# A change to a kernel

A Trainium2 kernel in raw Bass. Each change is traced through the code before it is run; then its result is given, and at the end why.

## The inputs

From the reference program:

~~~python
kernel_name = 'mk_seq_postln_d2_jaxref_r8_37ae21'
~~~

The reference program's inputs, by name, type and shape:

~~~text
L0_attn_x: float32 [4, 1024, 128]
L0_attn_t: float32 [512, 128]
L0_ffn_w_shared_in: float32 [128, 256]
L0_ffn_w_shared_out: float32 [128, 128]
L0_ffn_w1_shared: float32 [128, 256]
L0_ffn_w2: float32 [8, 128, 128]
L0_ffn_w_gate: float32 [128, 8]
L0_ffn_gate_bias: float32 [8]
L1_attn_phazor: float32 [128, 2]
L1_attn_phazor_init: float32 [128, 2]
L1_attn_last_conv_re: float32 [128]
L1_attn_last_conv_im: float32 [128]
L1_ffn_w_shared_in: float32 [128, 256]
L1_ffn_w_shared_out: float32 [128, 128]
L1_ffn_w1_shared: float32 [128, 256]
L1_ffn_w2: float32 [8, 128, 128]
L1_ffn_w_gate: float32 [128, 8]
L1_ffn_gate_bias: float32 [8]
~~~

## The kernel

This version passes the check below. Parts that the changes do not touch are left out, as marked.

~~~python
import numpy as np
import concourse.bass as bass
from concourse import mybir
from contextlib import ExitStack
F32 = mybir.dt.float32
ALU = mybir.AluOpType
ACT = mybir.ActivationFunctionType
AX = mybir.AxisListType
ADD, SUB, MUL = ALU.add, ALU.subtract, ALU.mult
P = 128
BATCH, TIME = 4, 1024
TAPS = 512
CHUNKS = TIME // P
WIDE = BATCH * P
HALF = WIDE // 2
GROUP = 512
TILES = GROUP // P
EXPERTS = 8
HALF_EXPERTS = EXPERTS // 2
EPS = 1e-5
FFT = 1536
BLOCKS = 6
ORDER = [3, 1, 5, 2, 4, 0]
ROOT = float(np.sqrt(3.0) / 2)
ROOT_P = float(1.0 / np.sqrt(P))
GROUPS = 2 * BATCH
UNITS = 2 * GROUPS
ROUTES = 2 * BATCH
NT = 2 * TILES
LAST = UNITS - 1
PARTS = 2
PART_TILES = TILES // PARTS
LOGITS = NT * EXPERTS
STRIP = 32
STRIPS = P // STRIP
STRIP_TOKENS = NT * P // STRIPS
DOUBLINGS = 10
SMALL_TABLES = 3
# ... lines 39 to 67 left out
def constants():
    return {
# ... lines 70 to 73 left out
        "rank": np.tile(np.arange(EXPERTS, 0, -1, dtype=np.float32), (P, 1, 1)),
    }
FWD = ["d06", "d24", "s15", "H", "re3", "V3", "d15", "A", "D", "B", "C", "re1", "re5", "V1", "V5",
       "E", "F", "G", "Em", "Ep", "Fm", "Fp", "V2", "V4", "re2", "re4", "k0", "k6"]
T_DVE = ["delta", "re3", "V3", "A", "C", "re1", "re5", "V1", "V5", "Em", "Ep", "Fm", "Fp", "re2", "re4",
         "k0", "k6"]
INV = ["a", "rm", "cc", "sm", "aR", "t2", "r", "g", "v", "uu", "p", "m", "gv", "s", "um",
       "e", "o", "ep", "t1", "q", "y3", "y0", "y6", "f", "qr", "qm", "w", "y1", "y5", "y7", "y2", "y4"]
U_READY = {1: "V1", 5: "V5", 3: "V3", 2: "re2", 4: "re4", 0: "k6"}
ROUTES_OF = [(0, 1), (2,), (3,), (4,), (5,), (6,), (7,)]
ROUTE_OF = {batch: r for r, batches in enumerate(ROUTES_OF) for batch in batches}
GATE_STEPS = 16
def gate_steps(r):
    return GATE_STEPS * r + (2 if r else 0)
PAIRS = [(0, 6), (2, 2), (1, 4), (3, 4)]
T_READY = {1: "V1", 5: "V5", 3: "V3", 2: "re2", 4: "re4", 0: "k6"}
def after(steps, name):
    return steps.index(name) + 1
TURNS = [(kind, half, i) for half in range(2) for kind in "fi" for i in range(BLOCKS)]
ROUTE_SLOT = {1: 1, 3: 2, 5: 3, 7: 4, 9: 5, 11: 6}
TURN_SLOT = {1: (4, 5), 2: (6, 7)}
# ... lines 95 to 104 left out
CH_TURN = {key: i for i, key in enumerate(channel_turns())}
def build(nc, d, out):
    ctx = ExitStack()
    with ctx:
        def sb(name, shape, dt=F32):
            return ctx.enter_context(nc.sbuf_tensor(name, shape, dt))
        def sem(name):
            return ctx.enter_context(nc.semaphore(name))
        xy = sb("xy", [P, CHUNKS, WIDE])
        y_all = xy[:].rearrange("p n (b c) -> p n b c", b=BATCH)
        def home(n, first=0, count=TILES):
            at = n % 2 * TILES + first
            return y_all[:, at:at + count, n % GROUPS // 2, :]
        first = sb("first", [P, 10240])
        second = sb("second", [P, 12288])
        third = sb("third", [P, 8704])
        def blocks(ap, n, size):
            return [ap[:, i * size:(i + 1) * size] for i in range(n)]
# ... lines 123 to 154 left out
        xT = [sb(f"xT{k}", [P, GROUP]) for k in range(GROUPS)]
        shifted, expo, key, pick = (sb(n, [P, 2 * NT, EXPERTS]) for n in ("shifted", "expo", "key", "pick"))
        gate = sb("gate", [P, 4, EXPERTS, TILES])
        gateT = [sb(f"gateT{i}", [4 * EXPERTS * TILES, P]) for i in range(2)]
        peak, total, rtotal, top, peak2, top2 = (sb(n, [P, 2 * NT]) for n in ("peak", "total", "rtotal", "top", "peak2", "top2"))
        junk = [xT[4 + e // 3][:, e % 3 * P:(e % 3 + 1) * P] for e in range(1 + EXPERTS)]
        ssq, ve, rs = ([sb(f"{n}{i}", [P, TILES]) for i in range(2)] for n in ("ssq", "ve", "rs"))
        ssq3, ve3, rs3 = ([sb(f"{n}{i}", [P, TILES]) for i in range(2)] for n in ("ssq3_", "ve3_", "rs3_"))
        stats1, sums1 = sb("stats1", [P, BATCH * NT, 6]), sb("sums1", [P, BATCH * NT, 2])
        nm1, dm1, qm1, se1, ve1, rs1, sh1 = (sb(n, [P, BATCH, NT])
                                             for n in ("nm1_", "dm1_", "qm1_", "se1_", "ve1_", "rs1_", "sh1_"))
        eps = sb("eps", [P, NT])
        half_neg, half_pos = sb("half_neg", [P, NT]), sb("half_pos", [P, 1])
        euler = sb("euler", [P, 1])
        phazor, phazor_init, last = sb("phazor", [P, 2]), sb("phazor_init", [P, 2]), sb("last", [P, 2])
# ... lines 170 to 174 left out
        ps = [ctx.enter_context(nc.psum_tensor(f"ps{i}", [P, GROUP], F32)) for i in range(8)]
# ... lines 176 to 183 left out
        def r_logit(r):
            return r_turned[r].rearrange("p (h j s) -> p j h s", h=2, j=STRIPS)[:, :, :, 0:EXPERTS]
        r_key, r_rest = route_ps[:, 0:2 * LOGITS], route_ps[:, 2 * LOGITS:4 * LOGITS]
        r_gateT = route_ps[:, 4 * LOGITS:4 * LOGITS + P]
        gates = nc.dram_tensor("gates", (ROUTES, 2 * EXPERTS * TILES, P), F32).ap()
# ... lines 189 to 197 left out
        products, spectra, z_block, z_kept = sem("products"), sem("spectra"), sem("z_block"), sem("z_kept")
        dve_inv = [sem(f"dve_inv{h}") for h in range(2)]
        pool_col, pool_tab, act_tab = sem("pool_col"), sem("pool_tab"), sem("act_tab")
        dve_ln1, pool_ln1, normed1 = sem("dve_ln1"), sem("pool_ln1"), sem("normed1")
        mean_found, centred = sem("mean_found"), sem("centred")
        ch_ready, ch_copied = sem("ch_ready"), sem("ch_copied")
# ... lines 204 to 217 left out
        T_KEPT = 2 * (BLOCKS - 1) + 1
        def spectra_after(half, i):
            return 2 * ((BLOCKS - 1) * half + i + 1)
        def x_turn(n):
            return CH_TURN[(1, n) if n < GROUPS else (3, n - GROUPS)] + 1
        LN1_STEPS = NT + 6
        SMALL_STEPS = 2 + 4 * (DOUBLINGS - 1) + 6 * SMALL_TABLES
        TABLE_STEPS = 2 * (DOUBLINGS - SMALL_TABLES) + 2
        block = ctx.enter_context(nc.Block())
        @block.sync
        def _(sp):
# ... lines 229 to 249 left out
            def write_gates(r):
                sp.wait_ge(gate_copied, r + 1)
                batches = ROUTES_OF[r]
                target = gates[batches[0]:batches[-1] + 1].rearrange("r a c -> (r a) c")
                sp.dma_start(target, gateT[r % 2][0:len(batches) * NT * EXPERTS]).then_inc(gate_written[r % 2], 16)
            def spread_part(n, r, g, part):
                first_row = (2 * g + part) * HALF_EXPERTS * TILES
# ... lines 257 to 293 left out
        def _(pe):
# ... lines 295 to 309 left out
            def bank_free(turn):
# ... lines 311 to 318 left out
                else:
                    pe.wait_ge(z_kept, 2 * (6 * half + i + 1))
            def transform_block(turn):
                kind, half, i = TURNS[turn]
                k = ORDER[i]
                bank_free(turn)
                if kind == "f":
                    pe.wait_ge(fwd_step[half], after(FWD, U_READY[k]))
                    matrix, source, done = fwd, u[half][k], x_block
                else:
                    if k:
                        pe.wait_ge(spectra, spectra_after(half, i))
                    else:
                        pe.wait_ge(products, 2 * (6 * half + i + 1))
                    matrix, source, done = inv, spec[half][k], z_block
                for o in range(2):
                    target = turn_ps[turn][:, o * HALF:(o + 1) * HALF]
                    if k == 0 and kind == "f":
                        last_ = mm(target, fwd[:, 0, 2 * o, :], source[o], start=True, stop=True)
                        continue
                    for q in range(2):
                        rows = prod[i % 2][q][:, o * HALF:(o + 1) * HALF] if k == 0 else source[q]
                        last_ = mm(target, matrix[:, k, 2 * o + q, :], rows, start=(q == 0), stop=(q == 1))
                last_.then_inc(done, 1)
            def channels(norm, k):
                turn = CH_TURN[(norm, k)]
                if norm == 1:
                    pe.wait_ge(normed1, k + 1)
                elif norm == 2:
                    pe.wait_ge(normed, k + 1)
                else:
                    pe.wait_ge(normed3, k + 1)
                if turn:
                    pe.wait_ge(ch_copied, turn)
                for t in range(TILES):
                    last_ = nc.tensor.transpose(to_ch[:, t * P:(t + 1) * P], home(k, t, 1).rearrange("p t c -> p (t c)"), ident[:])
                last_.then_inc(ch_ready, 1)
            def tokens3(m):
# ... lines 357 to 362 left out
                last_.then_inc(z_ready, 1)
            def logits(r):
                l = r // BATCH
                pe.wait_ge(ch_copied, x_turn(2 * r + 1))
                if r == 1:
                    pe.wait_ge(logits_kept, 1)
                elif r:
                    pe.wait_ge(gate_copied, ROUTE_OF[r])
                for j in range(STRIPS):
                    x = xT[2 * (r % BATCH) + j // 2]
                    last_ = mm(r_strips[STRIP * j:STRIP * (j + 1)], w_gate[l][:],
                               x[:, j % 2 * STRIP_TOKENS:(j % 2 + 1) * STRIP_TOKENS], start=True, stop=True)
                last_.then_inc(logits_done, 1)
            def turn_logits(r):
                pe.wait_ge(logits_kept, r + 1)
                for h in range(2):
                    last_ = nc.tensor.transpose(r_turned[r][:, h * P:(h + 1) * P], logit_rows[:, h * P:(h + 1) * P], ident[:])
                last_.then_inc(logits_turned, 1)
            def turn_gates(r):
                rows = len(ROUTES_OF[r]) * NT * EXPERTS
                pe.wait_ge(dve_gate, gate_steps(r + 1))
                nc.tensor.transpose(r_gateT[0:rows], gate[:].rearrange("p g e t -> p (g e t)")[:, 0:rows], ident[:]).then_inc(
                    gate_turned, 1)
            def hidden_shared(n):
                l, x = n // GROUPS, xT[n % GROUPS]
                pe.wait_ge(ch_copied, x_turn(n))
                if n == 0:
                    pe.wait_ge(z_kept, 12)
                else:
                    pe.wait_ge(silu_done, 2 * n)
                mm(gate_ps[:], w_sin[l][:, 0:P], x[:], start=True, stop=True).then_inc(gate_done, 1)
                if n:
                    pe.wait_ge(h_done, 2 * n - 1)
                mm(shared_ps[:], w_sin[l][:, P:2 * P], x[:], start=True, stop=True).then_inc(up_done, 1)
            def hidden_routed(n):
                l, x = n // GROUPS, xT[n % GROUPS]
                pe.wait_ge(silu_done, 2 * n + 1)
                mm(gate_ps[:], w_rin[l][:, 0:P], x[:], start=True, stop=True).then_inc(gate_done, 1)
                if n == 0:
                    pe.wait_ge(dve_gate, 4)
                if n == 1:
                    pe.wait_ge(h_done, 2)
                if n >= 2:
                    pe.wait_ge(scaled, EXPERTS * n)
                mm(routed_ps[:], w_rin[l][:, P:2 * P], x[:], start=True, stop=True).then_inc(up_done, 1)
            def tile_rows(target, n, t):
                l, at = n // GROUPS, slice(t * P, (t + 1) * P)
                mm(target[:, at], h_shared[n % 2][:, at], w_out[l][:, 0], start=True, stop=False)
                for e in range(EXPERTS):
                    if t == 0:
                        pe.wait_ge(scaled, EXPERTS * n + e + 1)
                    last_ = mm(target[:, at], hs[(EXPERTS * n + e) % 16][:, at], w_out[l][:, 1 + e], start=False,
                               stop=(e == EXPERTS - 1))
                return last_
            def experts(n, between):
                l = n // GROUPS
                pe.wait_ge(centred, (l + 1) * (1 + EXPERTS))
                if n >= 2:
                    pe.wait_ge(normed, n - 1)
                if n == 1:
                    pe.wait_ge(z_kept, 24)
                pe.wait_ge(h_done, 2 * n + 1)
                for t in range(TILES):
                    last_ = tile_rows(y_ps[n % 2], n, t)
                    if t == TILES - 1:
                        last_.then_inc(y_ready, 1)
                    for act_between in between.get(t, ()):
                        act_between()
            def last_experts():
                pe.wait_ge(normed, LAST - 1)
                pe.wait_ge(normed3, GROUPS)
                pe.wait_ge(h_done, 2 * LAST + 1)
                for part in range(PARTS):
                    for t in range(part * PART_TILES, (part + 1) * PART_TILES):
                        last_ = tile_rows(last_y[part], LAST, t)
                    last_.then_inc(y_ready, 1)
            def slot(n):
                if 2 <= n + 1 < UNITS:
                    hidden_shared(n + 1)
                if 0 <= n - 2 < GROUPS:
                    channels(2, n - 2)
                if n - 1 in ROUTE_SLOT:
                    turn_logits(ROUTES_OF[ROUTE_SLOT[n - 1]][0])
                if 2 <= n + 1 < UNITS:
                    hidden_routed(n + 1)
                if 0 <= n - 4 < GROUPS:
                    channels(3, n - 4)
                between = {t: [] for t in range(TILES)}
                if 0 <= n - 3 < GROUPS:
                    between[0].append(lambda: tokens3(n - 3))
                if n - 1 in ROUTE_SLOT:
                    between[1].append(lambda: turn_gates(ROUTE_SLOT[n - 1]))
                if n in TURN_SLOT:
                    between[2].append(lambda: channels(1, TURN_SLOT[n][0]))
                    between[3].append(lambda: channels(1, TURN_SLOT[n][1]))
                if n in ROUTE_SLOT:
                    between[3].append(lambda: logits(ROUTES_OF[ROUTE_SLOT[n]][0]))
                if n == LAST:
                    last_experts()
                else:
                    experts(n, between)
            def keep_running(count):
                for _ in range(count):
                    mm(to_ch[:, 0:HALF], idle_rows[:, 0:P], idle_rows, start=True, stop=True)
            pe.wait_ge(rows_set, 1)
            keep_running(8)
            pe.wait_ge(fwd_loaded[0], 16)
            filter_block(0)
            filter_block(1)
            pe.wait_ge(fwd_loaded[1], 16)
            filter_block(2)
            for turn in range(3):
                transform_block(turn)
            filter_block(3)
            pe.wait_ge(fwd_loaded[2], 16)
            filter_block(4)
            filter_block(5)
            for turn in range(3, 6):
                transform_block(turn)
            pe.wait_ge(inv_loaded, 16)
            for turn in range(6, 13):
                transform_block(turn)
            pe.wait_ge(const_loaded, 16 * 3)
            pe.wait_ge(weights_loaded[0], 16 * (5 + STRIPS))
            channels(1, 0)
            transform_block(13)
            channels(1, 1)
            transform_block(14)
            channels(1, 2)
            logits(0)
            channels(1, 3)
            turn_logits(0)
            logits(1)
            hidden_shared(0)
            turn_logits(1)
            transform_block(15)
            transform_block(16)
            hidden_routed(0)
            transform_block(17)
            turn_gates(0)
            transform_block(18)
            hidden_shared(1)
            transform_block(19)
            hidden_routed(1)
            for turn in range(20, 24):
                transform_block(turn)
            pe.wait_ge(weights_loaded[1], 16 * (5 + STRIPS))
            for n in range(UNITS):
                slot(n)
        @block.scalar
        def _(act):
            run = nc.scalar.activation
            act.dma_start(fwd[:, 1:4:2], d["fwd"][:, 1:4:2]).then_inc(fwd_loaded[0], 16)
            for b in (1, 3):
                for i, (n, step) in enumerate(PAIRS):
                    act.dma_start(y_all[:, n:n + step + 1:step, b], x_dram[:, n:n + step + 1:step, b]).then_inc(
                        x_loaded[b // 2][i], 16)
            act.dma_start(ident[:], d["ident"]).then_inc(const_loaded, 16)
            act.dma_start(centre[:], d["centre"]).then_inc(const_loaded, 16)
            act.dma_start(rank[:], d["rank"]).then_inc(const_loaded, 16)
            def keep_filter(i):
                k = ORDER[i]
                act.wait_ge(t_block, i + 1)
                if k == 0:
                    run(t_spec[:, 0:4], t_ps[i % 2][:].rearrange("p (a c) -> p a c", a=4), ACT.Copy).then_inc(t_kept, 1)
                    return
                at = 3 * k + 1
                run(t_spec[:, at:at + 2], t_ps[i % 2][:, 0:2 * P].rearrange("p (a c) -> p a c", a=2), ACT.Copy).then_inc(t_kept, 1)
                run(t_spec[:, at + 2], t_ps[i % 2][:, 0:P], ACT.Copy).then_inc(t_kept, 1)
            def keep_inverse(turn):
                _, half, i = TURNS[turn]
                act.wait_ge(z_block, 6 * half + i + 1)
                for o in range(2):
                    run(u[half][ORDER[i]][o], turn_ps[turn][:, o * HALF:(o + 1) * HALF], ACT.Copy).then_inc(z_kept, 1)
            def centre_weights(l):
                act.wait_ge(weights_loaded[l], 16 * (5 + STRIPS))
                for e in range(1 + EXPERTS):
                    run(junk[e], w_out[l][:, e], ACT.Copy, scale=-1.0 / P, accum_out=w_mean[l][:, e:e + 1]).then_inc(mean_found, 1)
                for e in range(1 + EXPERTS):
                    act.wait_ge(mean_found, l * (1 + EXPERTS) + e + 1)
                    run(w_out[l][:, e], w_out[l][:, e], ACT.Identity, bias=w_mean[l][:, e:e + 1]).then_inc(centred, 1)
            def normalise1(k):
                b, g = k // 2, k % 2
                act.wait_ge(pool_ln1, (b + 1) * 2)
                for t in range(TILES):
                    chunk = g * TILES + t
                    last_ = run(y_all[:, chunk, b, :], y_all[:, chunk, b, :], ACT.Identity,
                                bias=sh1[:, b, chunk:chunk + 1], scale=rs1[:, b, chunk:chunk + 1])
                last_.then_inc(normed1, 1)
            def copy_channels(norm, k):
                turn = CH_TURN[(norm, k)]
                act.wait_ge(ch_ready, turn + 1)
                if norm == 2:
                    if k >= 4:
                        act.wait_ge(driven, 2 * (k - 3))
                    target = x2T[k % 4]
                else:
                    if norm == 1 and k == GROUPS - 1:
                        act.wait_ge(scaled, EXPERTS)
                    target = xT[k][:]
                run(target, to_ch[:], ACT.Copy).then_inc(ch_copied, 1)
            def silu(n, kind):
                act.wait_ge(gate_done, 2 * n + kind + 1)
                if n:
                    act.wait_ge(h_done, 2 * n + kind - 1)
                run(sil[kind], gate_ps[:], ACT.Silu).then_inc(silu_done, 1)
            def keep_logits(r):
                act.wait_ge(logits_done, r + 1)
                if r == 1:
                    act.wait_ge(logits_turned, 1)
                run(logit_rows[:], r_strips, ACT.Identity, bias=bias[r // BATCH][:]).then_inc(logits_kept, 1)
            def exponentials(r):
                count = len(ROUTES_OF[r])
                act.wait_ge(dve_gate, gate_steps(r) + 2 * count)
                run(expo[:, 0:count * NT], shifted[:, 0:count * NT], ACT.Exp).then_inc(exp_done, 1)
            def copy_gates(r):
                act.wait_ge(gate_turned, r + 1)
                if r >= 2:
                    act.wait_ge(gate_written[r % 2], 16 * (r // 2))
                rows = len(ROUTES_OF[r]) * NT * EXPERTS
                run(gateT[r % 2][0:rows], r_gateT[0:rows], ACT.Copy).then_inc(gate_copied, 1)
            def tile(n, t):
                return home(n, t, 1).rearrange("p t c -> p (t c)")
            def squares(n):
                act.wait_ge(summed, n + 1)
                if n >= 2:
                    act.wait_ge(pool_ve, n - 1)
                for t in range(TILES):
                    last_ = run(tile(n, t), y_ps[n % 2][:, t * P:(t + 1) * P], ACT.Square, scale=ROOT_P,
                                accum_out=ssq[n % 2][:, t:t + 1])
# ... lines 593 to 605 left out
                last_.then_inc(squared, 1)
            def last_normalise(part):
                act.wait_ge(pool_rs, LAST + part + 1)
                for t in range(part * PART_TILES, (part + 1) * PART_TILES):
                    last_ = run(tile(LAST, t), last_y[part][:, t * P:(t + 1) * P], ACT.Copy, scale=rs[LAST % 2][:, t:t + 1])
                last_.then_inc(normed, 1)
            def squares3(m):
                act.wait_ge(z_added, m + 1)
                if m >= 2:
                    act.wait_ge(pool_ve3, m - 1)
                for t in range(TILES):
                    last_ = run(tile(m, t), to_tok3[:, t * P:(t + 1) * P], ACT.Square, scale=ROOT_P,
                                accum_out=ssq3[m % 2][:, t:t + 1])
                last_.then_inc(squared3, 1)
            def normalise3(m):
                act.wait_ge(pool_rs3, m + 1)
                for t in range(TILES):
                    last_ = run(tile(m, t), to_tok3[:, t * P:(t + 1) * P], ACT.Copy, scale=rs3[m % 2][:, t:t + 1])
                last_.then_inc(normed3, 1)
            def table_products(j):
                n, im = 1 << j, powers[:, j, 1:2]
                act.wait_ge(pool_tab, SMALL_STEPS)
                if j > SMALL_TABLES:
                    act.wait_ge(dve_tab, 2 * (j - SMALL_TABLES))
                run(cosT[:, n:2 * n], sinT[:, 0:n], ACT.Copy, scale=im).then_inc(act_tab, 1)
                run(sinT[:, n:2 * n], cosT[:, 0:n], ACT.Copy, scale=im).then_inc(act_tab, 1)
            def factor_products():
                act.wait_ge(dve_tab, TABLE_STEPS - 2)
                run(in_re, sinT[:], ACT.Copy, scale=phazor_init[:, 1:2]).then_inc(act_tab, 1)
                run(in_im, sinT[:], ACT.Copy, scale=phazor_init[:, 0:1]).then_inc(act_tab, 1)
            def slot(n):
                if n - 1 in ROUTE_SLOT:
                    keep_logits(ROUTES_OF[ROUTE_SLOT[n - 1]][0])
                if 2 <= n + 1 < UNITS:
                    silu(n + 1, 0)
                if 0 <= n - 2 < GROUPS:
                    copy_channels(2, n - 2)
                if 2 <= n + 1 < UNITS:
                    silu(n + 1, 1)
                if n - 1 in ROUTE_SLOT:
                    exponentials(ROUTE_SLOT[n - 1])
                if 0 <= n - 4 < GROUPS:
                    copy_channels(3, n - 4)
                if n:
                    squares(n - 1)
                if n == 1:
                    table_products(9)
                if n in TURN_SLOT:
                    normalise1(TURN_SLOT[n][0])
                if n:
                    normalise(n - 1)
                if n - 1 in ROUTE_SLOT:
                    copy_gates(ROUTE_SLOT[n - 1])
                if n == 1:
                    factor_products()
                if n in TURN_SLOT:
                    copy_channels(1, TURN_SLOT[n][0])
                    normalise1(TURN_SLOT[n][1])
                if 0 <= n - 3 < GROUPS:
                    squares3(n - 3)
                if n in TURN_SLOT:
                    copy_channels(1, TURN_SLOT[n][1])
                if 0 <= n - 3 < GROUPS:
                    normalise3(n - 3)
            for i in range(BLOCKS):
                keep_filter(i)
            centre_weights(0)
            for turn in range(6, 12):
                keep_inverse(turn)
            centre_weights(1)
            normalise1(0)
            normalise1(1)
            copy_channels(1, 0)
            normalise1(2)
            copy_channels(1, 1)
            normalise1(3)
            copy_channels(1, 2)
            keep_logits(0)
            copy_channels(1, 3)
            keep_logits(1)
            table_products(3)
            exponentials(0)
            silu(0, 0)
            silu(0, 1)
            copy_gates(0)
            table_products(4)
            keep_inverse(18)
            silu(1, 0)
            keep_inverse(19)
            table_products(5)
            silu(1, 1)
            keep_inverse(20)
            table_products(6)
            keep_inverse(21)
            table_products(7)
            keep_inverse(22)
            keep_inverse(23)
            table_products(8)
            for n in range(UNITS):
                slot(n)
            for part in range(PARTS):
                last_squares(part)
            for part in range(PARTS):
                last_normalise(part)
        @block.gpsimd
        def _(pool):
            tt, ts_ = nc.gpsimd.tensor_tensor, nc.gpsimd.tensor_scalar
            pool.dma_start(phazor[:], d["L1_attn_phazor"]).then_inc(param_loaded, 16)
            pool.dma_start(phazor_init[:], d["L1_attn_phazor_init"]).then_inc(param_loaded, 16)
            pool.dma_start(last[:, 0:1], d["L1_attn_last_conv_re"].rearrange("(p o) -> p o", o=1)).then_inc(param_loaded, 16)
            pool.dma_start(last[:, 1:2], d["L1_attn_last_conv_im"].rearrange("(p o) -> p o", o=1)).then_inc(param_loaded, 16)
            for l in range(2):
                nc.gpsimd.memset(w_gate[l][:], 0.0).then_inc(padded, 1)
                nc.gpsimd.memset(bias[l][:], 0.0).then_inc(padded, 1)
            nc.gpsimd.memset(half_neg[:], -0.5).then_inc(set_up, 1)
            nc.gpsimd.memset(eps[:], EPS).then_inc(set_up, 1)
            nc.gpsimd.memset(half_pos[:], 0.5).then_inc(set_up, 1)
            nc.gpsimd.memset(euler[:], float(np.e)).then_inc(set_up, 1)
            nc.gpsimd.memset(cosT[:, 0:1], 1.0).then_inc(pool_tab, 1)
            nc.gpsimd.memset(sinT[:, 0:1], 0.0).then_inc(pool_tab, 1)
            zr, zi = powers[:, :, 0], powers[:, :, 1]
            def decay():
                pool.wait_ge(param_loaded, 16 * 4)
                pool.wait_ge(set_up, 4)
                tt(col[:, 0:2], phazor[:], phazor[:], MUL).then_inc(pool_col, 1)
                pool.wait_ge(pool_col, 1)
                tt(col[:, 2:3], col[:, 0:1], col[:, 1:2], ADD).then_inc(pool_col, 1)
                pool.wait_ge(pool_col, 2)
                tt(col[:, 3:4], col[:, 2:3], half_pos[:, 0:1], ALU.pow).then_inc(pool_col, 1)
                tt(col[:, 4:5], col[:, 2:3], half_neg[:, 0:1], ALU.pow).then_inc(pool_col, 1)
                pool.wait_ge(pool_col, 4)
                ts_(powers[:, 0, 0:2], phazor[:], col[:, 4:5], None, MUL).then_inc(pool_col, 1)
                ts_(col[:, 5:6], col[:, 3:4], -1.0, None, MUL).then_inc(pool_col, 1)
                pool.wait_ge(pool_col, 6)
                tt(col[:, 6:7], euler[:, 0:1], col[:, 5:6], ALU.pow).then_inc(pool_col, 1)
                pool.wait_ge(pool_col, 7)
            def square_power(j):
                pool.wait_ge(pool_tab, 2 + 4 * j)
                re, im = zr[:, j:j + 1], zi[:, j:j + 1]
                tt(powers[:, j, 2:3], re, re, MUL).then_inc(pool_tab, 1)
                tt(powers[:, j, 3:4], im, im, MUL).then_inc(pool_tab, 1)
                ts_(powers[:, j + 1, 1:2], re, im, 2.0, MUL, MUL).then_inc(pool_tab, 1)
                pool.wait_ge(pool_tab, 2 + 4 * j + 3)
                tt(zr[:, j + 1:j + 2], powers[:, j, 2:3], powers[:, j, 3:4], SUB).then_inc(pool_tab, 1)
            def small_table(j):
                n, re, im = 1 << j, zr[:, j:j + 1], zi[:, j:j + 1]
                done = 2 + 4 * (DOUBLINGS - 1) + 6 * j
                pool.wait_ge(pool_tab, done)
                ts_(cosT[:, n:2 * n], cosT[:, 0:n], re, None, MUL).then_inc(pool_tab, 1)
                ts_(small_tmp[:, 0:n], sinT[:, 0:n], im, None, MUL).then_inc(pool_tab, 1)
                ts_(sinT[:, n:2 * n], cosT[:, 0:n], im, None, MUL).then_inc(pool_tab, 1)
                ts_(small_tmp[:, 8:8 + n], sinT[:, 0:n], re, None, MUL).then_inc(pool_tab, 1)
                pool.wait_ge(pool_tab, done + 4)
                tt(cosT[:, n:2 * n], cosT[:, n:2 * n], small_tmp[:, 0:n], SUB).then_inc(pool_tab, 1)
                tt(sinT[:, n:2 * n], sinT[:, n:2 * n], small_tmp[:, 8:8 + n], ADD).then_inc(pool_tab, 1)
            def first_state():
                re, im = zr[:, 0:1], zi[:, 0:1]
                tt(col[:, 8:9], last[:, 1:2], im, MUL).then_inc(pool_col, 1)
                tt(col[:, 9:10], last[:, 1:2], re, MUL).then_inc(pool_col, 1)
                tt(col[:, 12:13], last[:, 0:1], re, MUL).then_inc(pool_col, 1)
                tt(col[:, 13:14], last[:, 0:1], im, MUL).then_inc(pool_col, 1)
                pool.wait_ge(pool_col, 11)
                tt(col[:, 10:11], col[:, 12:13], col[:, 8:9], SUB).then_inc(pool_col, 1)
                tt(col[:, 11:12], col[:, 13:14], col[:, 9:10], ADD).then_inc(pool_col, 1)
            def product_sums(half, i):
                k, turn = ORDER[i], 6 * half + i
                pool.wait_ge(products, 2 * (turn + 1))
                p0, p1 = prod[turn % 2]
                tt(spec[half][k][0], p0[:, 0:HALF], p0[:, HALF:2 * HALF], SUB).then_inc(spectra, 1)
                tt(spec[half][k][1], p1[:, 0:HALF], p1[:, HALF:2 * HALF], ADD).then_inc(spectra, 1)
            def scale_shift1(b):
                pool.wait_ge(dve_ln1, (b + 1) * LN1_STEPS)
                tt(rs1[:, b], ve1[:, b], half_neg[:], ALU.pow).then_inc(pool_ln1, 1)
                pool.wait_ge(pool_ln1, b * 2 + 1)
                tt(sh1[:, b], nm1[:, b], rs1[:, b], MUL).then_inc(pool_ln1, 1)
            def root(n):
                pool.wait_ge(squared, n + 1)
                tt(ve[n % 2][:], ssq[n % 2][:], eps[:, 0:TILES], ADD).then_inc(pool_ve, 1)
                pool.wait_ge(pool_ve, n + 1)
                if n >= 2:
                    pool.wait_ge(normed, n - 1)
                tt(rs[n % 2][:], ve[n % 2][:], half_neg[:, 0:TILES], ALU.pow).then_inc(pool_rs, 1)
# ... lines 788 to 820 left out
            def slot(n):
                if n in (1, 2):
                    scale_shift1(n + 1)
                if n:
                    root(n - 1)
                if 0 <= n - 2 < GROUPS:
                    drive_state(n - 2)
                if 0 <= n - 3 < GROUPS:
                    root3(n - 3)
                if 0 <= n - 2 < GROUPS:
                    turn_state(n - 2)
# ... lines 832 to 853 left out
        def _(dve):
            tt, ts_, stt = nc.vector.tensor_tensor, nc.vector.tensor_scalar, nc.vector.scalar_tensor_tensor
            def filter_sums(piece):
                t = [t_in[:, n, :] for n in range(4)]
                A, C, Em, Ep = (t_w[:, i, :] for i in range(4))
                U = [[t_u[:, k, i, :] for i in range(2)] for k in range(BLOCKS)]
# ... lines 860 to 874 left out
                if piece == 2:
# ... lines 876 to 883 left out
                    tt(U[0][1], Em, U[4][1], SUB).then_inc(dve_t, 1)
            def forward_transform(half, piece):
                step = fwd_step[half]
                D, E, Em, Ep, Fm, Fp, d06, d24, s15, d15, A, B, F, G, H, C = work[half]
                x = [xy[:, n, half * HALF:(half + 1) * HALF] for n in range(CHUNKS)]
                v = u[half]
                def have(pair):
                    dve.wait_ge(x_loaded[half][pair], 16 * 2)
                def own(name):
                    dve.wait_ge(step, after(FWD, name))
                if piece == 0:
                    have(0)
                    tt(d06, x[0], x[6], SUB).then_inc(step, 1)
                    have(1)
                    tt(d24, x[2], x[4], SUB).then_inc(step, 1)
                    have(2)
                    tt(s15, x[1], x[5], ADD).then_inc(step, 1)
                    have(3)
                    own("s15")
                    tt(H, s15, x[7], SUB).then_inc(step, 1)
                    tt(v[3][0], d06, d24, SUB).then_inc(step, 1)
                    own("H")
                    tt(v[3][1], H, x[3], SUB).then_inc(step, 1)
                if piece == 1:
                    tt(d15, x[1], x[5], SUB).then_inc(step, 1)
                    stt(A, d24, 0.5, d06, MUL, ADD).then_inc(step, 1)
                    tt(D, x[2], x[4], ADD).then_inc(step, 1)
                    own("A")
                    tt(B, d15, x[7], SUB).then_inc(step, 1)
                    stt(C, H, 0.5, x[3], MUL, ADD).then_inc(step, 1)
                    own("B")
                    stt(v[1][0], B, ROOT, A, MUL, ADD).then_inc(step, 1)
                    stt(v[5][0], B, -ROOT, A, MUL, ADD).then_inc(step, 1)
                    own("C")
                    stt(v[1][1], D, ROOT, C, MUL, ADD).then_inc(step, 1)
                    stt(v[5][1], D, -ROOT, C, MUL, ADD).then_inc(step, 1)
                if piece == 2:
                    tt(E, x[0], x[6], ADD).then_inc(step, 1)
                    tt(F, s15, x[7], ADD).then_inc(step, 1)
                    tt(G, d15, x[7], ADD).then_inc(step, 1)
                    own("F")
                    tt(Em, E, x[3], SUB).then_inc(step, 1)
                    tt(Ep, E, x[3], ADD).then_inc(step, 1)
                    tt(Fm, F, D, SUB).then_inc(step, 1)
                    tt(Fp, F, D, ADD).then_inc(step, 1)
                if piece == 3:
                    own("G")
                    tt(v[2][1], G, d24, ADD).then_inc(step, 1)
                    tt(v[4][1], G, d24, SUB).then_inc(step, 1)
                    own("Fp")
                    stt(v[2][0], Fm, 0.5, Em, MUL, ADD).then_inc(step, 1)
                    stt(v[4][0], Fp, -0.5, Ep, MUL, ADD).then_inc(step, 1)
                    tt(v[0][0], Ep, Fp, ADD).then_inc(step, 1)
                    tt(v[0][1], Em, Fm, SUB).then_inc(step, 1)
            def multiply_spectra(half, i):
                k, turn = ORDER[i], 6 * half + i
                bank = turn_ps[TURNS.index(("f", half, i))]
                if half == 0:
                    dve.wait_ge(t_kept, 2 * (i + 1) if k else T_KEPT)
                dve.wait_ge(x_block, turn + 1)
                if turn == BLOCKS + 1:
                    dve.wait_ge(z_block, BLOCKS)
                elif turn >= 2:
                    dve.wait_ge(spectra, spectra_after((turn - 2) // BLOCKS, (turn - 2) % BLOCKS))
                x = bank[:].rearrange("p (o b c) -> p o b c", o=2, b=2)
                for which in range(2):
                    at = 3 * k + 1 + which if k else 2 * which
                    t = t_spec[:, at:at + 2, :].unsqueeze(2).to_broadcast([P, 2, 2, P])
                    tt(prod[turn % 2][which].rearrange("p (o b c) -> p o b c", o=2, b=2), x, t, MUL).then_inc(products, 1)
            def inverse_transform(half, part):
                (R0, R6), (R1, S1), (R2, S2), (R3, S3), (R4, S4), (R5, S5) = u[half]
                a, rm, cc, sm, t2, r, g_, p, v, uu, gv, m, s_, um, aR, e = work[half]
                o, q, t1, ep, f, w = a, cc, rm, uu, g_, v
                qr, qm = a, rm
                y = [xy[:, n, half * HALF:(half + 1) * HALF] for n in range(CHUNKS)]
                kept, step = 12 * half, dve_inv[half]
                def own(name):
                    dve.wait_ge(step, after(INV, name))
                if part == 0:
                    dve.wait_ge(z_kept, kept + 6)
                    tt(a, R1, R5, ADD).then_inc(step, 1)
                    tt(rm, R1, R5, SUB).then_inc(step, 1)
                    tt(cc, S1, S5, ADD).then_inc(step, 1)
                    tt(sm, S1, S5, SUB).then_inc(step, 1)
                    own("cc")
                    tt(aR, a, R3, ADD).then_inc(step, 1)
                    tt(t2, cc, S3, SUB).then_inc(step, 1)
                    stt(r, cc, 0.5, S3, MUL, ADD).then_inc(step, 1)
                    stt(g_, a, 0.5, R3, MUL, SUB).then_inc(step, 1)
                    dve.wait_ge(z_kept, kept + 10)
                    tt(v, S2, S4, SUB).then_inc(step, 1)
                    tt(uu, S2, S4, ADD).then_inc(step, 1)
                    tt(p, R2, R4, ADD).then_inc(step, 1)
                    tt(m, R2, R4, SUB).then_inc(step, 1)
                    own("uu")
                    tt(gv, g_, v, ADD).then_inc(step, 1)
                    stt(s_, rm, ROOT, uu, MUL, ADD).then_inc(step, 1)
                    stt(um, rm, -ROOT, uu, MUL, ADD).then_inc(step, 1)
                if part == 1:
                    dve.wait_ge(z_kept, kept + 12)
                    own("um")
                    tt(e, R0, R6, ADD).then_inc(step, 1)
                    tt(o, R0, R6, SUB).then_inc(step, 1)
                    own("e")
                    tt(ep, e, p, ADD).then_inc(step, 1)
                    own("o")
                    tt(t1, o, m, SUB).then_inc(step, 1)
                    stt(q, m, 0.5, o, MUL, ADD).then_inc(step, 1)
                    own("t1")
                    tt(y[3], t1, t2, ADD).then_inc(step, 1)
                    tt(y[0], ep, aR, ADD).then_inc(step, 1)
                    tt(y[6], ep, aR, SUB).then_inc(step, 1)
                    stt(f, p, -0.5, e, MUL, ADD).then_inc(step, 1)
                if part == 2:
                    own("y3")
                    tt(qr, q, r, ADD).then_inc(step, 1)
                    tt(qm, q, r, SUB).then_inc(step, 1)
                    own("f")
                    stt(w, sm, ROOT, f, MUL, ADD).then_inc(step, 1)
                    own("qm")
                    tt(y[1], qr, s_, ADD).then_inc(step, 1)
                    tt(y[5], qr, s_, SUB).then_inc(step, 1)
                    tt(y[7], qm, um, ADD).then_inc(step, 1)
                    own("w")
                    tt(y[2], w, gv, ADD).then_inc(step, 1)
                    tt(y[4], w, gv, SUB).then_inc(step, 1)
            def moments1(b):
                stats, sums = stats1[:, b * NT:(b + 1) * NT], sums1[:, b * NT:(b + 1) * NT]
                dve.wait_ge(dve_inv[b // 2], len(INV))
                for n in range(NT):
                    nc.vector.bn_stats(stats[:, n, :], y_all[:, n, b, :]).then_inc(dve_ln1, 1)
                even, odd = stats[:, :, 1:3], stats[:, :, 4:6]
                done = b * LN1_STEPS + NT
                dve.wait_ge(dve_ln1, done)
                tt(sums, even, odd, ADD).then_inc(dve_ln1, 1)
                tt(dm1[:, b], even[:, :, 0], odd[:, :, 0], SUB).then_inc(dve_ln1, 1)
                dve.wait_ge(dve_ln1, done + 1)
                ts_(nm1[:, b], sums[:, :, 0], -0.5, None, MUL).then_inc(dve_ln1, 1)
                dve.wait_ge(dve_ln1, done + 2)
                stt(qm1[:, b], dm1[:, b], 0.25, dm1[:, b], MUL, MUL).then_inc(dve_ln1, 1)
                ts_(se1[:, b], sums[:, :, 1], 1.0 / P, EPS, MUL, ADD).then_inc(dve_ln1, 1)
                dve.wait_ge(dve_ln1, done + 5)
                tt(ve1[:, b], se1[:, b], qm1[:, b], ADD).then_inc(dve_ln1, 1)
            def best(target, source):
                nc.vector.tensor_reduce(target, source, AX.X, ALU.max).then_inc(dve_gate, 1)
            def route_first(r):
                batches = ROUTES_OF[r]
                done, count = gate_steps(r), len(batches) * NT
                def own(n):
                    dve.wait_ge(dve_gate, done + n)
                def all_(tile):
                    return tile[:, 0:count]
                def over_experts(ap):
                    return ap.unsqueeze(2).to_broadcast([P, count, EXPERTS])
                def strips(ap):
                    return ap.rearrange("p (j h) -> p j h", h=2)
                key_ = r_key.rearrange("p (a e) -> p a e", e=EXPERTS)[:, 0:count]
                dve.wait_ge(logits_turned, batches[-1] + 1)
                for i, b in enumerate(batches):
                    best(strips(peak[:, i * NT:(i + 1) * NT]), r_logit(b))
                own(len(batches))
                for i, b in enumerate(batches):
                    at = slice(i * NT, (i + 1) * NT)
                    tt(shifted[:, at].rearrange("p (j h) e -> p j h e", h=2), r_logit(b),
                       strips(peak[:, at]).unsqueeze(3).to_broadcast([P, STRIPS, 2, EXPERTS]), SUB).then_inc(dve_gate, 1)
                first_ = 2 * len(batches)
                own(first_)
                stt(key_, all_(shifted), 0.0, rank[:].to_broadcast([P, count, EXPERTS]), ALU.is_equal, MUL).then_inc(dve_gate, 1)
                own(first_ + 1)
                best(all_(top), key_)
                own(first_ + 2)
                tt(key_, key_, over_experts(all_(top)), ALU.is_equal).then_inc(dve_gate, 1)
            def route_second(r):
                batches = ROUTES_OF[r]
                done, count = gate_steps(r) + 2 * (len(batches) - 1), len(batches) * NT
                def own(n):
                    dve.wait_ge(dve_gate, done + n)
                def all_(tile):
                    return tile[:, 0:count]
                def over_experts(ap):
                    return ap.unsqueeze(2).to_broadcast([P, count, EXPERTS])
                key_, rest = (ap.rearrange("p (a e) -> p a e", e=EXPERTS)[:, 0:count] for ap in (r_key, r_rest))
                ranks = rank[:].to_broadcast([P, count, EXPERTS])
                dve.wait_ge(exp_done, r + 1)
                nc.vector.tensor_reduce(all_(total), all_(expo), AX.X, ADD).then_inc(dve_gate, 1)
                own(6)
                nc.vector.reciprocal(all_(rtotal), all_(total)).then_inc(dve_gate, 1)
                own(5)
                stt(rest, key_, -2.0, all_(expo), MUL, ADD).then_inc(dve_gate, 1)
                own(8)
                best(all_(peak2), rest)
                own(9)
                tt(all_(key), rest, over_experts(all_(peak2)), ALU.is_equal).then_inc(dve_gate, 1)
                own(10)
                tt(rest, ranks, all_(key), MUL).then_inc(dve_gate, 1)
                own(11)
                best(all_(top2), rest)
                own(12)
                tt(all_(pick), rest, over_experts(all_(top2)), ALU.is_equal).then_inc(dve_gate, 1)
                own(13)
                tt(key_, key_, all_(pick), ADD).then_inc(dve_gate, 1)
                own(14)
                tt(key_, key_, all_(expo), MUL).then_inc(dve_gate, 1)
                own(15)
                if r:
                    dve.wait_ge(gate_turned, r)
                groups = 2 * len(batches)
                tt(gate[:, 0:groups].rearrange("p g e t -> p g t e"), key_.rearrange("p (g t) e -> p g t e", t=TILES),
                   over_experts(all_(rtotal)).rearrange("p (g t) e -> p g t e", t=TILES), MUL).then_inc(dve_gate, 1)
            def hidden(n, kind):
                dve.wait_ge(up_done, 2 * n + kind + 1)
                dve.wait_ge(silu_done, 2 * n + kind + 1)
                if kind == 0:
                    target, up = h_shared[n % 2], shared_ps
                else:
                    target, up = (routed_ps if n else h_first)[:], routed_ps
                tt(target, up[:], sil[kind], MUL).then_inc(h_done, 1)
            def scale_rows(n, between):
                dve.wait_ge(h_done, 2 * n + 2)
                rows = routed_ps if n else h_first
                if n == 1:
                    dve.wait_ge(spectra, spectra_after(1, BLOCKS - 2))
                for e in range(EXPERTS):
                    if e % HALF_EXPERTS == 0:
                        dve.wait_ge(spread_done[n % 2][e // HALF_EXPERTS], 16 * (n // 2 + 1))
                    tt(hs[(EXPERTS * n + e) % 16], rows[:], wbc[n % 2][:, e], MUL).then_inc(scaled, 1)
                    if e in between:
                        between[e]()
            def tiles(ap):
                return ap.rearrange("p (t c) -> p t c", c=P)
            def add_input(n):
                dve.wait_ge(y_ready, n + 1)
                tt(tiles(y_ps[n % 2][:]), tiles(y_ps[n % 2][:]), home(n), ADD).then_inc(summed, 1)
            def last_input(part):
                y = tiles(last_y[part][:])[:, part * PART_TILES:(part + 1) * PART_TILES]
                dve.wait_ge(y_ready, LAST + part + 1)
                tt(y, y, home(LAST, part * PART_TILES, PART_TILES), ADD).then_inc(summed, 1)
            def add_tokens(m):
                dve.wait_ge(z_ready, m + 1)
                tt(tiles(to_tok3[:]), tiles(to_tok3[:]), home(m), ADD).then_inc(z_added, 1)
            def scan(m):
                lo, hi = m % 2 * GROUP, (m % 2 + 1) * GROUP
                dve.wait_ge(pool_col, 13)
                for part in range(2):
                    dve.wait_ge(driven, 2 * m + part + 1)
                    if m >= 2:
                        dve.wait_ge(turned, 2 * m - 3 + part)
                    if m % 2:
                        dve.wait_ge(scanned, 2 * m - 1 + part)
                    start = state[part][:, lo - 1:lo] if m % 2 else col[:, 10 + part:11 + part]
                    nc.vector.tensor_tensor_scan(state[part][:, lo:hi], col[:, 6:7].to_broadcast([P, GROUP]),
                                                 drive[part][m % 2], start, MUL, ADD).then_inc(scanned, 1)
            def table_sums(j):
                n, re, done = 1 << j, powers[:, j, 0:1], 2 * (j - SMALL_TABLES)
                dve.wait_ge(act_tab, done + 2)
                if done:
                    dve.wait_ge(dve_tab, done)
                stt(cosT[:, n:2 * n], cosT[:, 0:n], re, cosT[:, n:2 * n], MUL, SUB).then_inc(dve_tab, 1)
                stt(sinT[:, n:2 * n], sinT[:, 0:n], re, sinT[:, n:2 * n], MUL, ADD).then_inc(dve_tab, 1)
            def factor_sums():
                dve.wait_ge(act_tab, TABLE_STEPS)
                stt(in_re, cosT[:], phazor_init[:, 0:1], in_re, MUL, ADD).then_inc(dve_tab, 1)
                stt(in_im, cosT[:], phazor_init[:, 1:2], in_im, MUL, SUB).then_inc(dve_tab, 1)
            def slot(n):
                if n:
                    add_input(n - 1)
                if n == 1:
                    inverse_transform(1, 1)
                if n == 2:
                    moments1(3)
                if 2 <= n + 1 < UNITS:
                    hidden(n + 1, 0)
                if n - 1 in ROUTE_SLOT:
                    route_first(ROUTE_SLOT[n - 1])
                if 2 <= n + 1 < UNITS:
                    hidden(n + 1, 1)
                if n - 1 in ROUTE_SLOT:
                    route_second(ROUTE_SLOT[n - 1])
                between = {}
                if n == 1:
                    inverse_transform(1, 2)
                    moments1(2)
                    between[0] = lambda: table_sums(8)
                    between[4] = lambda: table_sums(9)
                if 0 <= n - 3 < GROUPS:
                    between[2 if n - 1 in ROUTE_SLOT else 7] = lambda: add_tokens(n - 3)
                if 2 <= n + 1 < UNITS:
                    scale_rows(n + 1, between)
                if n == 1:
                    factor_sums()
                if 0 <= n - 2 < GROUPS:
                    scan(n - 2)
            nc.vector.memset(idle_rows, 0.0).then_inc(rows_set, 1)
            filter_sums(0)
            filter_sums(1)
            forward_transform(0, 0)
            forward_transform(0, 1)
            filter_sums(2)
            forward_transform(0, 2)
            multiply_spectra(0, 0)
            forward_transform(0, 3)
            for i in range(1, 6):
                multiply_spectra(0, i)
            forward_transform(1, 0)
            for part in range(3):
                inverse_transform(0, part)
            moments1(0)
            moments1(1)
            multiply_spectra(1, 0)
            forward_transform(1, 1)
            multiply_spectra(1, 1)
            multiply_spectra(1, 2)
            forward_transform(1, 2)
            forward_transform(1, 3)
            route_first(0)
            multiply_spectra(1, 3)
            route_second(0)
            hidden(0, 0)
            hidden(0, 1)
            table_sums(3)
            multiply_spectra(1, 4)
            multiply_spectra(1, 5)
            table_sums(4)
            hidden(1, 0)
            hidden(1, 1)
            table_sums(5)
            scale_rows(0, {})
            table_sums(6)
            scale_rows(1, {})
            table_sums(7)
            inverse_transform(1, 0)
            for n in range(UNITS):
                slot(n)
            for part in range(PARTS):
                last_input(part)
INPUTS = ["L0_attn_x", "L0_attn_t", "L0_ffn_w_shared_in", "L0_ffn_w_shared_out", "L0_ffn_w1_shared", "L0_ffn_w2",
          "L0_ffn_w_gate", "L0_ffn_gate_bias", "L1_attn_phazor", "L1_attn_phazor_init", "L1_attn_last_conv_re",
          "L1_attn_last_conv_im", "L1_ffn_w_shared_in", "L1_ffn_w_shared_out", "L1_ffn_w1_shared", "L1_ffn_w2",
          "L1_ffn_w_gate", "L1_ffn_gate_bias"]
def kernel(**inputs):
    import concourse.bacc as bacc
    from concourse.bass_utils import run_bass_kernel_spmd
    nc = bacc.Bacc("TRN2", target_bir_lowering=False, num_devices=1)
    arrays, aps = {}, {}
    for name, value in [(n, inputs[n]) for n in INPUTS] + list(constants().items()):
        a = np.ascontiguousarray(value)
        arrays[f"in_{name}"] = a
        aps[name] = nc.dram_tensor(f"in_{name}", a.shape, mybir.dt.from_np(a.dtype), kind="ExternalInput").ap()
    out = nc.dram_tensor("out_0", (BATCH, TIME, P), F32, kind="ExternalOutput").ap()
    build(nc, aps, out)
    r = run_bass_kernel_spmd(nc, [arrays], core_ids=[0])
    return r.results[0]["out_0"]
~~~

## The check

Each version is built for the chip and then run in the instruction-level simulator with its race detector on. The run must end, and the outputs must be finite and agree with the reference within bounds. A version can fail by a data race, a semaphore race, a deadlock, NaN or inf, wrong values, a read of memory that it has not written, or a refusal by the build. The simulator fills memory that was never written with NaN and refuses most reads of bytes that still belong to an earlier tile.

## Change 1, to the kernel above

~~~diff
--- before.py
+++ after.py
@@ -484,27 +484,34 @@
                 transform_block(turn)
             pe.wait_ge(const_loaded, 16 * 3)
             pe.wait_ge(weights_loaded[0], 16 * (5 + STRIPS))
+            for count in (16, 20, 24, 28, 32):
+                pe.wait_ge(dve_inv[0], count)
+                keep_running(3)
+            for count in (NT, LN1_STEPS, LN1_STEPS + NT):
+                pe.wait_ge(dve_ln1, count)
+                keep_running(3)
             channels(1, 0)
+            channels(1, 1)
             transform_block(13)
-            channels(1, 1)
+            logits(0)
+            channels(1, 2)
             transform_block(14)
-            channels(1, 2)
-            logits(0)
+            turn_logits(0)
             channels(1, 3)
-            turn_logits(0)
+            hidden_shared(0)
             logits(1)
-            hidden_shared(0)
+            transform_block(15)
             turn_logits(1)
-            transform_block(15)
             transform_block(16)
             hidden_routed(0)
             transform_block(17)
+            transform_block(18)
             turn_gates(0)
-            transform_block(18)
             hidden_shared(1)
             transform_block(19)
+            transform_block(20)
             hidden_routed(1)
-            for turn in range(20, 24):
+            for turn in range(21, 24):
                 transform_block(turn)
             pe.wait_ge(weights_loaded[1], 16 * (5 + STRIPS))
             for n in range(UNITS):
@@ -1191,27 +1198,27 @@
             moments1(1)
             multiply_spectra(1, 0)
             forward_transform(1, 1)
+            forward_transform(1, 2)
             multiply_spectra(1, 1)
+            forward_transform(1, 3)
             multiply_spectra(1, 2)
-            forward_transform(1, 2)
-            forward_transform(1, 3)
             route_first(0)
             multiply_spectra(1, 3)
             route_second(0)
+            multiply_spectra(1, 4)
             hidden(0, 0)
             hidden(0, 1)
+            multiply_spectra(1, 5)
             table_sums(3)
-            multiply_spectra(1, 4)
-            multiply_spectra(1, 5)
-            table_sums(4)
             hidden(1, 0)
             hidden(1, 1)
+            table_sums(4)
+            scale_rows(0, {})
             table_sums(5)
-            scale_rows(0, {})
+            inverse_transform(1, 0)
             table_sums(6)
             scale_rows(1, {})
             table_sums(7)
-            inverse_transform(1, 0)
             for n in range(UNITS):
                 slot(n)
             for part in range(PARTS):
~~~

### Trace

1. The hunks, in order.
   - PE: adds waits on `dve_inv[0]` at 16..32 and on `dve_ln1` at 8, 14 and 22. Each is followed by `keep_running(3)`, which writes `to_ch` and reads `idle_rows`.
   - PE: reorders `channels(1, k)`, `logits`, `turn_logits`, `hidden_shared(0)` and transforms 13-20, touching their PSUM banks, `ch_ready`, `x_block`, `z_block` and `gate_done`.
   - DVE: `forward_transform(1, 2)` and `(1, 3)` move ahead of `multiply_spectra(1, 1)` and `(1, 2)`.
   - DVE: `multiply_spectra(1, 4)` and `(1, 5)` move around `hidden(0, *)`. `table_sums(4)` moves behind `hidden(1, 1)`, `table_sums(5)` behind `scale_rows(0)`, and `inverse_transform(1, 0)` ahead of `scale_rows(1)`.
   - The ACT, Pool and SP streams are unchanged.

2. Can the new PE waits be met? `INV` has 32 names, so 32 is reachable. `LN1_STEPS` = 8 + 6 = 14, so 8, 14 and 22 come from `moments1(0)` and the eight `bn_stats` of `moments1(1)`. DVE needs only `z_kept` 12 for these, which comes from transforms 6-11, already issued. The waits are met.

3. Does `keep_running` hit a live bank? Count 16 is `e`, which follows `dve.wait_ge(z_kept, kept + 12)`, so every half-0 inverse bank has been copied. The old `channels(1, 0)` wrote `to_ch` while transform 12's bank was still unread by `multiply_spectra(1, 0)`, which implies a separate bank. The definition of `idle_rows` and what overlays it are left out, so that operand stays undecided.

4. Do the early PE moves stall? `channels(1, 0)` and `(1, 1)` need `normed1` 2, hence `pool_ln1` 2. `logits(0)` needs `ch_copied` 2, and ACT runs `normalise1(2)` before that copy, needing `pool_ln1` 4. `moments1(0)` and `(1)` both precede `multiply_spectra(1, 0)`, so DVE supplies them. Pool's main order and `bank_free` are left out. No printed line blocks here.

5. Route path: `route_first(0)` waits `logits_turned` 2, because `ROUTES_OF[0]` is (0, 1). `turn_logits(1)` follows transform 15, whose `re2` comes from `forward_transform(1, 3)`, ahead of `route_first(0)` as before. `multiply_spectra(1, 4)` waits `x_block` 11, from transform 16. `multiply_spectra(1, 5)` waits 12, from transform 17, and `hidden(0, *)` before it needs only `hidden_shared(0)`, `hidden_routed(0)` and silus 1 and 2. These proceed on the printed waits.

6. Table doublings now share a chain with the silus. The ACT order is `table_products(4)`, `keep_inverse(18)`, `silu(1, 0)`, `keep_inverse(19)`, `table_products(5)`, `keep...` only after `silu(1, 1)`. The DVE order is now `table_sums(3)`, `hidden(1, 0)`, `hidden(1, 1)`, `table_sums(4)`.
   - `table_sums(3)` waits `act_tab` 2 and raises `dve_tab` to 2.
   - `table_products(4)` waits `dve_tab` 2*(4-3) = 2, passes, and raises `act_tab` to 4.
   - `silu(1, 0)` waits `gate_done` 3 and `h_done` 1, and gives `silu_done` 3.
   - `hidden(1, 0)` waits `up_done` 3 and `silu_done` 3, and gives `h_done` 3.
   - `hidden(1, 1)` waits `silu_done` 2*1+1+1 = 4.
   - The fourth `silu_done` is `silu(1, 1)`, behind `table_products(5)` on ACT.
   - `table_products(5)` runs `act.wait_ge(dve_tab, 2 * (j - SMALL_TABLES))` = 4.

7. Could anything else bring `dve_tab` to 4? Its printed increments are in `table_sums` and `factor_sums`, both DVE. The second pair belongs to `table_sums(4)`, which sits behind `hidden(1, 1)`. `factor_sums` is in slot 1, later still. Could ACT step past its wait? The Trainium skill's PSUM page calls the ScalarE and VectorE queues strict FIFO, and each wait stands in its own engine's stream. The cycle is closed: DVE needs `silu_done` 4, ACT needs `dve_tab` 4. The old order had `table_sums(4)` ahead of `hidden(1, 0)`, so `dve_tab` was 4 in time.

8. Remaining moves. `inverse_transform(1, 0)` and `scale_rows(1)` lie behind the cycle and are never reached. The hoisted `forward_transform(1, 2)` and `(1, 3)` write `work[1]` and `u[1]` after `z_kept` 12, so half-0 transform reads are finished. `hidden_shared(0)` ahead of `logits(1)` keeps its `z_kept` 12 wait.

9. Weighing: the `idle_rows` overlay is only an open possibility on hidden lines. The wait cycle is certain on every schedule: `hidden(1, 1)` on DVE and `table_products(5)` on ACT stop for ever, and PE then stalls on later products of both. The forecast is a deadlock.

Verdict before the run: it deadlocks (chance of passing: 3 in 100).

### Result

The version deadlocked.

~~~text
DeadlockException: Deadlock detected!
simulate(): machine quiescent with 16 timeline(s) still parked — deadlock:
  Core 0: DVE waits for ACT, ACT waits for DVE.
  Core 0: DVE is stuck at I-2874 (TensorTensor, kernel.py:1107): silu_done (Sem158) is 3 and m
~~~

## Trying a fix

Steps 6 and 7 found it: `silu_done` 3 holds DVE in `hidden(1, 1)`; the message is cut before ACT's line. With the ACT order unchanged, `table_sums(4)` must precede `hidden(1, 1)`. Same slip: `inverse_transform(1, 0)` needs `z_kept` 22, `keep_inverse(22)` follows `table_products(7)`, and that needs `dve_tab` 8 from `table_sums(6)`.

~~~diff
--- before.py
+++ after.py
@@ -1212,10 +1212,10 @@
             table_sums(3)
             hidden(1, 0)
+            table_sums(4)
             hidden(1, 1)
-            table_sums(4)
             scale_rows(0, {})
             table_sums(5)
+            table_sums(6)
             inverse_transform(1, 0)
-            table_sums(6)
             scale_rows(1, {})
             table_sums(7)
~~~

`table_products(4)` precedes `silu(1, 0)`, so `table_sums(4)` can raise `dve_tab` to 4 and free `silu(1, 1)`. `table_sums(6)` needs only `act_tab` 8, behind `keep_inverse(20)`, and then frees `table_products(7)` and `keep_inverse(22)`. No count changes. What remains is a left-out wait in the spreads before `table_sums(5)`, or a race over `idle_rows` or another overlay that the deadlock hid. These are smaller than the printed evidence for a pass. Chance of passing: 80 in 100.

The patched version passed the check.

The run confirms that the two swaps together let every wait be met, though not on a chip; the second swap was not run alone. They remove both cycles and shorten two of the DVE moves: `table_sums(4)` still stands behind `hidden(1, 0)`, and `inverse_transform(1, 0)` still stands ahead of `scale_rows(1)`. Reordering ACT's `table_products` and silus is another place to mend the first cycle. The forecast's "needs only `act_tab` 8" is false: `table_sums(6)` also waits `dve_tab` 6. The spread wait and overlay were guesses at left-out lines.

## Why change 1 failed

Two in-order streams stop for good when each holds the increment that the other awaits behind its own wait; the trace takes the order from the Trainium skill's PSUM page. Before the change, `table_sums(4)` stood ahead of `hidden(1, 0)`, and `inverse_transform(1, 0)` came last, behind `table_sums(7)`.

The same rule applies to the second cycle, which was not run alone. A chip would hang too: the semaphore values follow from the code, and the skill's page on debugging hangs lists unsatisfiable waits.

The trace in hindsight. The cause was reached. Steps 6 and 7 decided it, and both hold. Step 8 left a gap: it set `inverse_transform(1, 0)` aside as behind the first cycle, and so did not test it against ACT's `table_products(7)` and `keep_inverse(22)`. The patched version removes that second cycle as well. Step 3 left the `idle_rows` overlay undecided, and step 4 rested partly on the left-out `channel_turns`, `bank_free` and Pool order. The PE additions and reorders are unchanged in the patched version, so the check found no fault in them.

To carry over. When an engine's calls are reordered across semaphore waits and increments shared with another engine, write both engines' orders side by side and compute every wait. After finding one cycle, go on to the later moved calls, since another may lie behind it.
